# A change to a kernel

A Trainium2 kernel in raw Bass. Each change is traced through the code before it is run; then its result is given, and at the end why.

## The inputs

From the reference program:

~~~python
kernel_name = 'mk_metaformer_d2_conv_nchw96_d6ddd1'
~~~

The reference program's inputs, by name, type and shape:

~~~text
x: float32 [32, 96, 56, 56]
L0_conv_w_exp: float32 [576, 96]
L0_conv_g1: float32 [576]
L0_conv_b1: float32 [576]
L0_conv_m1: float32 [576]
L0_conv_v1: float32 [576]
L0_conv_w_dw: float32 [576, 1, 3, 3]
L0_conv_g2: float32 [576]
L0_conv_b2: float32 [576]
L0_conv_m2: float32 [576]
L0_conv_v2: float32 [576]
L0_conv_w_se1: float32 [24, 576]
L0_conv_b_se1: float32 [24]
L0_conv_w_se2: float32 [576, 24]
L0_conv_b_se2: float32 [576]
L0_conv_w_proj: float32 [96, 576]
L0_conv_g3: float32 [96]
L0_conv_b3: float32 [96]
L0_conv_m3: float32 [96]
L0_conv_v3: float32 [96]
L0_ffn_W1: float32 [384, 96]
L0_ffn_b1: float32 [384]
L0_ffn_W2: float32 [96, 384]
L0_ffn_b2: float32 [96]
L1_conv_w1: float32 [96, 96]
L1_conv_b1: float32 [96]
L1_conv_w21: float32 [96, 96]
L1_conv_b21: float32 [96]
L1_conv_w22: float32 [96, 96]
L1_conv_b22: float32 [96]
L1_conv_w3: float32 [96, 96]
L1_conv_b3: float32 [96]
L1_conv_gn1_w: float32 [96]
L1_conv_gn1_b: float32 [96]
L1_conv_gn2_w: float32 [96]
L1_conv_gn2_b: float32 [96]
L1_ffn_W1: float32 [384, 96]
L1_ffn_b1: float32 [384]
L1_ffn_W2: float32 [96, 384]
L1_ffn_b2: float32 [96]
~~~

## The kernel

This version passes the check below. Parts that the changes do not touch are left out, as marked.

~~~python
import concourse.bass as bass
from concourse import mybir
fp32, fp16, fp8, i32 = mybir.dt.float32, mybir.dt.float16, mybir.dt.float8e5, mybir.dt.int32
ALU = mybir.AluOpType
ACT = mybir.ActivationFunctionType
NIMG, C, HH, WW = 32, 96, 56, 56
NPOS = HH * WW
ROWS = 7
NT = HH // ROWS
TW = ROWS * WW
MID, SEH = 576, 24
NCH = MID // 128
CW = MID - NCH * 128
NCK = NCH + 1
PW = WW + 2
TAPS = 9
HALF = HH // 2
NT4 = HALF // ROWS
HID, NHC = 4 * C, 4 * C // 128
# ... lines 20 to 28 left out
RING = 3
def weave(*lists):
    at = [((n + 0.5) / len(x), j, s) for j, x in enumerate(lists) for n, s in enumerate(x)]
    return [s for _, _, s in sorted(at, key=lambda a: a[:2])]
def lagged(first, second, lag):
    out = []
    for t in range(NT + lag):
        if t < NT:
            out += first(t)
        if t >= lag:
# ... lines 39 to 133 stand in the diff
    WEXP = sb("w_exp", [C, MID], fp32)
    BN = sb("bn", [128, 8, NCK], fp32)
    SCB = sb("bn_affine", [128, 4, NCK], fp32)
    WDW = sb("w_dw", [128, NCK, TAPS], fp32)
    BSE2 = sb("b_se2", [128, NCK], fp32)
    WP = sb("w_proj", [128, NCK, C], fp32)
    WPS = sb("w_proj_gated", [128, NCK, C], fp32)
    SE1 = sb("w_se1", [128, NCK, SEH], fp32)
# ... lines 142 to 144 left out
    B3 = sb("bn3_bias", [C, 1], fp32)
    DG = sb("w_dw_diag", [128, TAPS, 128], fp32)
    CEN = sb("centering", [C, C], fp32)
# ... lines 148 to 150 left out
    VL1 = sb("v_l1", [C, 8], fp32)
    W3S = sb("w3_scaled", [C, C], fp32)
    W1Q = sb("w1_q", [C, 2, HID], fp8)
# ... lines 154 to 160 stand in the diff
    Y = {th: sb(f"rstd_{th}", [VR, VW], fp32) for th in "ab"}
    TMP = {th: sb(f"newton_{th}", [VR, VW], fp32) for th in "ab"}
    ST = sb("bn_stats", [C, NT, 6], fp32)
    GN = sb("gn_small", [C, 12], fp32)
    AG_M, AG_V, MU, DV, EV, GV, GY, GT, GA, GC, GM, B3C = range(12)
    banks = [nc.alloc_psum_tensor(f"bank{n}", [128, 512], fp32) for n in range(4)]
    ring, small = banks[:RING], banks[3]
    PB = nc.alloc_psum_tensor("b_banks", [128, 4, 512], fp32)
    VPS = {"a": small[0:C, 0:VW], "b": small[0:C, 128:128 + VW]}
    SEP1, SEP2 = small[0:SEH, 256:257], small[:, 260:260 + NCK]
    GNP = PB[0:C, 3, 400:404]
    names = """weights_loaded late_loaded constants_ready setup_dve setup_pool
# ... lines 173 to 178 left out
        combos_done gelus_done pair_added gelus_added w3_scaled conv3_done conv3_added""".split()
    sem = {n: nc.alloc_semaphore(n) for n in names}
# ... lines 181 to 183 left out
    stored = [nc.alloc_semaphore(f"stored{t}") for t in range(NT)]
    N_EXP = NCH * NT + NT4 + 1
# ... lines 186 to 192 stand in the diff
        return max(count, 0) if isinstance(count, int) else count
    def settle(eng, i):
        if not isinstance(i, int):
            eng.sem_inc(sem["settled"], 1)
    def tile(buf, t, p=C):
        return buf[0:p, t * TW:(t + 1) * TW]
    def mid_rows(n, r, rows, lo=0, hi=128, c=1):
        return Hm[n][lo:hi, :].rearrange("p (h w) -> p h w", w=PW)[:, r:r + rows, c:c + WW]
    def g_rows(r, rows):
        a = (r + 1) * GP + 1
        return G[:, a:a + rows * GP].rearrange("p (h w) -> p h w", w=GP)[:, :, 0:WW]
    def rows(ap):
        return ap.rearrange("p (h w) -> p h w", w=WW)
    def wait_bank(pe, prev, m):
        if prev is None:
            return
        (name, *a), back = prev
# ... lines 210 to 215 stand in the diff
        elif name == "expand4":
            pe.wait_ge(sem["activated1"], at(N_ACT1 * i + ACT0[NCH] + a[0] + 1))
        elif name == "halo4":
            pe.wait_ge(sem["activated1"], at(N_ACT1 * i + ACT0[NCH] + NT4 + 2))
        elif name == "dw4":
            pe.wait_ge(sem["activated2_4"], at(NT4 * i + a[0] + 1))
        elif name == "proj":
            pe.wait_ge(sem["layer0_done"], at(NT * i + a[0] + 1))
    def gpsimd_newton(y, v, tmp, s, base):
        n = 0
        for _ in range(3):
# ... lines 227 to 240 left out
    def vector_seed(y, v, s, base):
        nc.vector.wait_ge(sem[s], at(base + 1))
        nc.vector.tensor_scalar(y.bitcast(i32), v.bitcast(i32), 1, None, ALU.logical_shift_right)\
            .then_inc(sem[s], 1)
# ... lines 245 to 252 stand in the diff
            dram = var_dram_a if th == "a" else var_dram_b
            sp.dma_start(dram.rearrange("(r c) -> r c", c=VW), Y[th][:, :])\
                .then_inc(sem[f"rstd_stored_{th}"], 16)
            sp.wait_ge(sem[f"rstd_stored_{th}"], at(16 * count))
            settle(sp, i)
        def rstd_in(th, t, q, norm_before):
            buf = (RA if th == "a" else RB)[t % 2]
            sp.wait_ge(sem[f"normed_{th}"], at(norm_before))
            dram = var_dram_a if th == "a" else var_dram_b
            sp.dma_start(buf[:, :], dram[t * TW:(t + 1) * TW].partition_broadcast(C))\
# ... lines 263 to 270 stand in the diff
                rstd_out("a", NEWT * (n + 1), n + 1, None)
                sp.wait_ge(sem["layer0_done"], at(NT * a))
                settle(sp, i)
            elif name == "norm_a":
# ... lines 275 to 284 stand in the diff
                sp.wait_ge(sem["normed_b"], at(NT * q))
                rstd_out("b", NEWT * (q + 1), q + 1, None)
            elif name == "norm":
                L, t = arg
                rstd_in("b", t, None, NT * (3 * b + L) + t - 1)
            elif name == "shift":
                t = arg[0]
                sp.wait_ge(sem["gelu1_done"], at(NT // 2 * b + min((ROWS * t + ROWS) // (2 * ROWS) + 1, NT // 2)))
# ... lines 293 to 307 left out
            elif name == "proj":
                t = arg[0]
                if t == 0:
                    sp.wait_ge(sem["s_stored"], at(16 * NT * (a + 1)))
# ... lines 312 to 318 left out
            elif name == "add" and arg[0] == 1:
                t = arg[1]
# ... lines 321 to 327 stand in the diff
    def load_s(sp, a, t):
# ... lines 329 to 336 stand in the diff
            for j in range(VT):
                r = VT * t + j
# ... lines 339 to 344 stand in the diff
                if t == 0:
                    pe.wait_ge(sem["x_loaded"], at(16 * (n + 1)))
                wait_bank(pe, prev, i)
                mm(ring[bank][0:C, 0:TW], CEN[:, :], tile(XA, t), start=True, stop=True)\
                    .then_inc(sem["centered_a"], 1)
            elif name == "var_a":
                t = arg[0]
                if t == 0:
                    pe.wait_ge(sem["seed_a"], at(3 * n))
                    pe.wait_ge(sem["seed_b"], at(9 * b + 4))
                pe.wait_ge(sem["squared_a"], at(NT * n + t + 1))
                var_rows("a", t, SQA[t % 2])
            elif name == "expand":
# ... lines 358 to 361 left out
                wait_bank(pe, prev, i)
                mm(ring[bank][:, 0:TW], WEXP[:, 128 * k:128 * k + 128], tile(XCA, t), start=True, stop=True)\
                    .then_inc(sem["expanded"], 1)
            elif name == "expand4":
                t = arg[0]
                wait_bank(pe, prev, i)
                for h in range(2):
                    last = mm(ring[bank][CW * h:CW * h + CW, 0:TW], WEXP[:, 128 * NCH:MID],
                              tile(XCA, NT4 * h + t), start=True, stop=True)
                last.then_inc(sem["expanded"], 1)
            elif name == "halo4":
                wait_bank(pe, prev, i)
                for h, r in enumerate((HALF, HALF - 1)):
                    last = mm(ring[bank][CW * h:CW * h + CW, 0:WW], WEXP[:, 128 * NCH:MID],
                              XCA[:, r * WW:(r + 1) * WW], start=True, stop=True)
                last.then_inc(sem["expanded"], 1)
            elif name == "dw4":
                t = arg[0]
# ... lines 380 to 399 stand in the diff
                for k in range(NCK):
                    last = mm(SEP2[:, k:k + 1], SE2[:, 128 * k:128 * k + 128], S1[:, :], start=True, stop=True)
                last.then_inc(sem["se_matmul"], 1)
            elif name == "proj":
# ... lines 404 to 406 left out
                wait_bank(pe, prev, i)
                o = ring[bank][0:C, 0:TW]
                for k in range(NCH):
                    mm(o, WPS[:, k, :], tile(ACC[k], t, 128), start=(k == 0), stop=False)
                h = t // NT4
                mm(o, WPS[CW * h:CW * h + CW, NCH, :],
                   ACC4[CW * h:CW * h + CW, (t % NT4) * TW:(t % NT4 + 1) * TW], start=False, stop=True)\
                    .then_inc(sem["projected"], 1)
# ... lines 415 to 444 stand in the diff
                pe.wait_ge(sem["up_evacuated"], at(NT * (2 * b + f) + t))
                pe.wait_ge(sem["normed_b"], at(NT * (3 * b + 2 * f) + t + 1))
                settle(pe, i)
                for c in range(NHC):
                    last = mm(PB[:, c, 0:TW], W1Q[:, f, 128 * c:128 * c + 128], tile(XN8, t),
                              start=True, stop=True)
                last.then_inc(sem["up_done"], 1)
            elif name == "down":
                f, t = arg
                pe.wait_ge(sem["down_evacuated"], at(NT * (2 * b + f) + t))
                pe.wait_ge(sem["quantised"], at(NT * (2 * b + f) + t + 1))
                settle(pe, i)
                for c in range(NHC):
                    last = mm(PB[0:C, 3, 0:TW], W2Q[:, f, c, :], Q8[t % 2][:, c, :],
                              start=(c == 0), stop=(c == NHC - 1))
                last.then_inc(sem["down_done"], 1)
# ... lines 461 to 467 stand in the diff
            elif name == "gn":
                q = 2 * b + arg[0]
                for n_, col in ((1, AG_M), (4, EV)):
                    pe.wait_ge(sem["gn_vector"], at(GN_V * q + n_))
                    mm(GNP[:, n_ // 4:n_ // 4 + 1], MEAN[:, :], GN[:, col:col + 1], start=True, stop=True)\
                        .then_inc(sem["gn_matmul"], 1)
            elif name == "gn_weights":
# ... lines 475 to 477 left out
            elif name == "combo":
                t = arg[0]
                pe.wait_ge(shifted[t % 2], at(16 * N_SHIFT * (NT // 2 * b + t // 2 + 1)))
                for p in range(2):
# ... lines 482 to 485 left out
                    for v in range(2):
                        last = mm(rows(PB[0:C, 2 * p + v, 0:TW]), WL1[:, 1 + p, :],
                                  SH[t % 2][:, 2 * p + v, :].rearrange("p (h w) -> p h w", w=GP)[:, :, 0:WW],
                                  start=True, stop=True)
                    last.then_inc(sem["combos_done"], 1)
            elif name == "conv3":
                t = arg[0]
# ... lines 493 to 503 stand in the diff
            f(xc, src, ACT.Copy)
            f(sq, src, ACT.Square).then_inc(sem[s], 1)
        for (name, *arg), bank, _ in steps:
            if name == "center_a":
# ... lines 508 to 512 left out
                act.wait_ge(sem["centered_a"], at(NT * n + t + 1))
                center_out(ring[bank][0:C, 0:TW], tile(XCA, t), SQA[t % 2][:, :], "squared_a")
# ... lines 515 to 534 stand in the diff
            elif name == "halo4":
                act.wait_ge(sem["expanded"], at(N_EXP * a + MM0[NCH] + NT4 + 1))
                for h, r in enumerate((2 + HALF, 1)):
                    lo, hi = CW * h, CW * h + CW
                    f(mid_rows(0, r, 1, lo, hi), rows(ring[bank][lo:hi, 0:WW]), ACT.Silu,
# ... lines 540 to 559 stand in the diff
                f(S1[:, :], SEP1, ACT.Silu, scale=1.0 / NPOS, bias=BSE1[:, :]).then_inc(sem["se_scalar"], 1)
            elif name == "se3":
                act.wait_ge(sem["se_vector"], at(3 * a + 1))
# ... lines 563 to 572 stand in the diff
                act.wait_ge(sem["quantised"], at(q - 1))
                act.wait_ge(sem["up_done"], at(q + 1))
                f(Y16[t % 2][:, :, :], PB[:, 0:NHC, 0:TW], ACT.Copy).then_inc(sem["up_evacuated"], 1)
# ... lines 576 to 583 left out
            elif name == "down":
# ... lines 585 to 588 left out
                f(Y2[t % 2][:, :], PB[0:C, 3, 0:TW], ACT.Copy).then_inc(sem["down_evacuated"], 1)
# ... lines 590 to 596 left out
            elif name == "gelu1":
# ... lines 598 to 600 left out
                r = g_rows(2 * ROWS * u, 2 * ROWS)
                f(r, r, ACT.Gelu, scale=GN[:, GA:GA + 1], bias=GN[:, GC:GC + 1]).then_inc(sem["gelu1_done"], 1)
# ... lines 603 to 614 stand in the diff
            dve.wait_ge(sem[f"rstd_{th}"], at(NEWT * q))
            dve.wait_ge(sem[f"rstd_stored_{th}"], at(16 * q))
            s = f"seed_{th}"
            v.tensor_scalar(V[th][:, :], VPS[th][0:VR, :], 1.0 / C, eps, ALU.mult, ALU.add).then_inc(sem[s], 1)
            vector_seed(Y[th][:, :], V[th][:, :], s, 3 * q)
        for (name, *arg), bank, _ in steps:
            if name == "rstd_a":
                seed("a", n, EPS_LNC)
            elif name == "norm_a":
                t = arg[0]
                dve.wait_ge(rstd_loaded["a"][t % 2], at(16 * (NT // 2 * n + t // 2 + 1)))
# ... lines 626 to 646 stand in the diff
            elif name == "se2":
                dve.wait_ge(sem["se_matmul"], at(2 * a + 2))
                v.tensor_tensor(GATE[:, 0, :], SEP2, BSE2[:, :], ALU.add).then_inc(sem["se_vector"], 1)
            elif name == "se3":
                dve.wait_ge(sem["se_scalar"], at(2 * a + 2))
                v.tensor_scalar(GATE[:, 2, :], GATE[:, 1, :], 0.5, 0.5, ALU.mult, ALU.add)\
                    .then_inc(sem["se_vector"], 1)
                dve.wait_ge(sem["se_vector"], at(3 * a + 2))
                dve.wait_ge(sem["projected"], at(NT * a))
                v.tensor_tensor(WPS[:, :, :], WP[:, :, :],
                                GATE[:, 2, :].unsqueeze(2).to_broadcast([128, NCK, C]), ALU.mult)\
# ... lines 658 to 667 stand in the diff
                seed("b", 3 * b + arg[0], EPS_B[arg[0]])
            elif name == "norm":
                L, t = arg
                if L == 1:
                    dve.wait_ge(rstd_loaded["b"][t % 2], at(16 * (NT // 2 * (3 * b + L) + t // 2 + 1)))
                    v.tensor_tensor(tile(XCB, t), tile(XCB, t), RB[t % 2][:, :], ALU.mult)\
                        .then_inc(sem["normed_b"], 1)
                else:
                    dve.wait_ge(sem["up_done"], at(NT * (2 * b + L // 2)))
                    dve.wait_ge(rstd_loaded["b"][t % 2], at(16 * (NT // 2 * (3 * b + L) + t // 2 + 1)))
                    settle(dve, i)
                    v.tensor_tensor(tile(XN8, t), tile(XCB, t), RB[t % 2][:, :], ALU.mult, saturate=False)\
                        .then_inc(sem["normed_b"], 1)
            elif name == "quant":
                g, t = arg
                q = NT * (2 * b + g) + t
                dve.wait_ge(sem["up_evacuated"], at(q + 1))
                for c in range(NHC):
                    last = v.tensor_scalar(Y16[t % 2][:, c, :], Y16[t % 2][:, c, :], B1Q[:, g, c:c + 1], 0.0,
                                           ALU.add, ALU.max)
                last.then_inc(sem["biased"], 1)
            elif name == "add":
                g, t = arg
                q = NT * (2 * b + g) + t
                dve.wait_ge(sem["down_evacuated"], at(q + 1))
# ... lines 693 to 697 left out
            elif name == "conv1":
                t = arg[0]
                dve.wait_ge(sem["conv1_evacuated"], at(NT * b + t + 1))
                v.bn_stats(ST[:, t, :], g_rows(ROWS * t, ROWS)).then_inc(sem["stats_done"], 1)
            elif name == "gn":
# ... lines 703 to 713 left out
                v.bn_aggr(GN[:, AG_M:AG_V + 1], ST[:, :, :]).then_inc(sem["gn_vector"], 1)
# ... lines 715 to 718 left out
                v.scalar_tensor_tensor(out=col(EV), in0=col(DV), scalar=col(DV), in1=col(AG_V),
                                       op0=ALU.mult, op1=ALU.add).then_inc(sem["gn_vector"], 1)
# ... lines 721 to 724 left out
            elif name == "gn_weights":
                dve.wait_ge(sem["gn_pool"], at(GN_P * (2 * b + 2)))
                v.tensor_scalar(W3S[:, :], WL1[:, 3, :], GN[:, GA:GA + 1], None, ALU.mult)\
                    .then_inc(sem["w3_scaled"], 1)
                dve.wait_ge(sem["gn_matmul"], at(5 * (b + 1)))
                v.tensor_tensor(GN[:, B3C:B3C + 1], GNP[:, 2:3], VL1[:, 3:4], ALU.add)\
# ... lines 731 to 749 stand in the diff
                th, q = ("a", n) if name == "rstd_a" else ("b", 3 * b + arg[0])
                pool.wait_ge(sem[f"seed_{th}"], at(3 * (q + 1)))
                gpsimd_newton(Y[th][:, :], V[th][:, :], TMP[th][:, :], f"rstd_{th}", NEWT * q)
            elif name == "norm_a":
                t = arg[0]
                pool.wait_ge(sem["normed_a"], at(NT * n + t + 1))
                g.tensor_tensor(tile(XA, t), tile(XA, t), tile(XCA, t), ALU.add).then_inc(sem["xplus_a"], 1)
            elif name == "gn":
                q = 2 * b + arg[0]
                base = GN_P * q
                if arg[0]:
                    pool.wait_ge(sem["gelu1_done"], at(NT // 2 * (b + 1)))
                else:
                    pool.wait_ge(sem["w3_scaled"], at(2 * b))
                pool.wait_ge(sem["gn_vector"], at(GN_V * (q + 1)))
                def col(c):
                    return GN[:, c:c + 1]
                gpsimd_newton(col(GY), col(GV), col(GT), "gn_pool", base)
                pool.wait_ge(sem["gn_pool"], at(base + NEWT))
                gain = VL1[:, 4 + 2 * arg[0]:5 + 2 * arg[0]]
                offset = VL1[:, 5 + 2 * arg[0]:6 + 2 * arg[0]]
                g.tensor_tensor(col(GA), col(GY), gain, ALU.mult).then_inc(sem["gn_pool"], 1)
                pool.wait_ge(sem["gn_pool"], at(base + NEWT + 1))
                g.tensor_tensor(col(GT), col(GA), col(MU), ALU.mult).then_inc(sem["gn_pool"], 1)
                pool.wait_ge(sem["gn_pool"], at(base + NEWT + 2))
                g.tensor_tensor(col(GC), offset, col(GT), ALU.subtract).then_inc(sem["gn_pool"], 1)
# ... lines 776 to 788 stand in the diff
             (SE2[:, :], w["w_se2"]), (BSE1[:, :], w["b_se1"]), (BN3[:, :], w["bn3"]),
             (bn3_rows, w["bn3_gv"].partition_broadcast(128)), (WL1[:, :, :], w["w_l1"]),
             (VL1[:, :], w["v_l1"]), (w1_raw, w["w1"]), (w2_raw, w["w2"]), (b1_raw, w["b1"]),
             (b2_raw, w["b2"])]
    n_pool_setup = 9
    rv, ry, rt = (ACC[2][:, 256 * n:256 * n + 2 * NCK + 1 + C] for n in range(3))
    q8_tmp = Q8[0][:, 0, 0:2 * NHC]
    q8_tmp2 = Q8[1][0:C, 0, 0:2]
    def setup_vector(dve):
# ... lines 798 to 811 left out
        for _ in range(3):
# ... lines 813 to 835 left out
        then(v.tensor_copy(q8_tmp2, b2_raw, saturate=False))
        v.tensor_copy(B2Q[:, :], q8_tmp2).then_inc(sem["constants_ready"], 1)
        dve.wait_ge(sem["constants_ready"], 1)
    def setup_gpsimd(pool):
        g = nc.gpsimd
        g.memset(CEN[:, :], -1.0 / C).then_inc(sem["setup_pool"], 1)
# ... lines 842 to 851 left out
        g.memset(Hm[1][:, :], 0.0).then_inc(sem["setup_pool"], 1)
# ... lines 853 to 878 stand in the diff
            for dst, src in loads:
                sp.dma_start(dst, src).then_inc(sem["weights_loaded"], 16)
            run(sp, sync_steps)
            for t in range(NT):
                sp.wait_ge(stored[t], 16 * NIMG)
        @block.gpsimd
        def _(pool):
            setup_gpsimd(pool)
            pool.wait_ge(sem["constants_ready"], 1)
            run(pool, gpsimd_steps)
        @block.vector
        def _(dve):
# ... lines 891 to 894 left out
        def _(act):
            act.wait_ge(sem["constants_ready"], 1)
# ... lines 897 to 899 left out
        def _(pe):
            pe.wait_ge(sem["constants_ready"], 1)
            pe.wait_ge(sem["late_loaded"], 1)
            run(pe, tensor_steps)
def kernel(**inputs):
# ... lines 905 to 908 left out
    def chunks(v):
        full = v[:NCH * 128].reshape(NCH, 128, *v.shape[1:])
        last = np.concatenate([v[NCH * 128:]] * 2)[None]
# ... lines 912 to 938 left out
    var_a = nc.dram_tensor("rstd_row_a", (NPOS,), fp32).ap()
# ... lines 940 to 943 left out
~~~

## The check

Each version is built for the chip and then run in the instruction-level simulator with its race detector on. The run must end, and the outputs must be finite and agree with the reference within bounds. A version can fail by a data race, a semaphore race, a deadlock, NaN or inf, wrong values, a read of memory that it has not written, or a refusal by the build. The simulator fills memory that was never written with NaN and refuses most reads of bytes that still belong to an earlier tile.

## Change 1, to the kernel above

~~~diff
--- before.py
+++ after.py
@@ -39,95 +39,103 @@
             out += second(t - lag)
     return out
 def schedule(do_a, do_b, do_next):
-    dw = [[("dw", k, j) for j in range(TAPS)] if do_a else [] for k in range(NCH)]
-    silu2 = [[("silu2", k)] if do_a else [] for k in range(NCH)]
+    def halves(k):
+        return [("dw", k, h, j) for h in range(2) for j in range(TAPS)] if do_a else []
+    dw0, dw1, dw2, dw3 = (halves(k) for k in range(NCH))
+    dw0 = dw0[TAPS:]
+    next_dw = [("dw", 0, 0, j) for j in range(TAPS)] if do_next else []
+    silu2 = [[("silu2", k, h) for h in range(2)] if do_a else [] for k in range(NCH)]
     expand = [[("expand", k, t) for t in range(NT)] if do_a else [] for k in range(NCH)]
     expand4 = [("pad4",)] + [("expand4", t) for t in range(NT4)] + [("halo4",)] if do_a else []
-    dw4 = [("dw4", t) for t in range(NT4)] if do_a else []
+    dw4 = [s for t in range(NT4) for s in (("dw4", t), ("dw4_more", t, 3), ("dw4_more", t, 6))] if do_a else []
     se = [("se1",), ("se2",), ("se3",)] if do_a else []
-    proj = [("proj", t) for t in range(NT)] if do_a else []
-    def ln(n):
-        return lagged(lambda t: [("center", n, t)], lambda t: [("var", n, t)], 1) + [("rstd", n)]
-    def norm(n):
-        return [("norm", n, t) for t in range(NT)]
     def ffn(f):
         n = 2 * f
+        lags = 3 if f else 5
         return [[("norm", n, t), ("up", f, t)] * (t < NT) + [("quant", f, t - 1)] * (1 <= t <= NT)
-                + [("down", f, t - 2)] * (2 <= t <= NT + 1) + [("add", f, t - 3)] * (t >= 3)
-                for t in range(NT + 3)]
+                + [("down", f, t - 2)] * (2 <= t <= NT + 1) + [("add", f, t - 3)] * (3 <= t <= NT + 2)
+                + ([("center", 1, t - 4)] * (4 <= t <= NT + 3) + [("var", 1, t - 5)] * (t >= 5)) * (f == 0)
+                for t in range(NT + lags)]
     b = do_b
-    next_ln = lagged(lambda t: [("center_a", t)], lambda t: [("var_a", t)], 1) + [("rstd_a",)] if do_next else []
+    next_ln = lagged(lambda t: [("center_a", t)], lambda t: [("var_a", t)], 1) if do_next else []
     next_expand = lagged(lambda t: [("norm_a", t)], lambda t: [("expand", 0, t)], 1) if do_next else []
-    f0 = sum(ffn(0), []) if b else []
+    f0 = ffn(0) if b else [[]] * (NT + 5)
     f1 = ffn(1) if b else [[]] * (NT + 3)
-    conv1 = lagged(lambda t: [("norm", 1, t)], lambda t: [("conv1", t)], 1) if b else []
+    conv1 = lagged(lambda t: [("norm", 1, t)], lambda t: [("conv1", t)], 1)
     combos = [("gelu1", 0)] + [s for t in range(NT) for s in
                                ([("gelu1", t // 2 + 1)] if t % 2 == 0 and t // 2 + 1 < NT // 2 else [])
                                + [("shift", t)] + ([("combo", t - 1)] if t else [])
-                               + ([("sum", t - 2)] if t > 1 else [])] \
-        + [("combo", NT - 1), ("sum", NT - 2), ("sum", NT - 1)]
-    combos = combos if b else []
+                               + ([("sum", t - 3)] if t > 2 else [])] \
+        + [("combo", NT - 1), ("sum", NT - 3), ("sum", NT - 2), ("sum", NT - 1)]
     ln2 = []
     for t in range(NT + 2):
         ln2 += [("conv3", t)] * (t < NT) + [("center", 2, t - 1)] * (1 <= t <= NT) + [("var", 2, t - 2)] * (t > 1)
-    ln2 = ln2 + [("rstd", 2)] if b else []
-    def if_b(x):
-        return x if b else []
-    out = [("load_x",)] if do_next else []
-    out += weave(dw[0][:4], if_b(ln(0)))
-    out += weave(expand[1], dw[0][4:6])
-    out += weave(dw[0][6:], f0[:10])
-    out += silu2[0]
-    out += weave(expand4, dw[1][:1], f0[10:18])
-    out += weave(dw4[:3], dw[1][1:4], f0[18:])
-    out += weave(dw[1][4:7], if_b(ln(1)))
-    out += weave(dw4[3:] + expand[2], dw[1][7:])
-    out += silu2[1]
-    out += weave(dw[2][:3], conv1)
-    out += if_b([("gn", 0)])
-    out += weave(expand[3], dw[2][3:5])
-    out += weave(dw[2][5:], combos)
-    out += if_b([("gn", 1)])
-    out += silu2[2]
-    out += weave(next_ln, dw[3][:3])
-    out += if_b([("gn_weights",)])
-    out += weave(ln2, dw[3][3:6])
-    out += weave(next_expand, dw[3][6:])
-    out += silu2[3] + f1[0] + f1[1] + se
-    for t in range(2, NT + PROJ_LAG):
-        out += f1[t] if t < NT + 3 else []
-        out += proj[t - PROJ_LAG:t - PROJ_LAG + 1] if t >= PROJ_LAG else []
-    return out
-PROJ_LAG = 4
-USES_RING = ("center_a", "expand", "expand4", "halo4", "dw4", "proj")
+    def if_b(*x):
+        return list(x) if b else []
+    def flat(groups):
+        return sum(groups, [])
+    out = if_b(("rstd", 0))
+    out += weave(expand[1], dw0[:6]) + silu2[0][:1]
+    out += weave(flat(f0[:2]), dw0[6:])
+    out += silu2[0][1:] + ([("load_x",)] if do_next else [])
+    out += weave(flat(f0[2:6]), expand4, dw1[:5])
+    out += weave(flat(f0[6:]), dw1[5:12], dw4[:7])
+    out += if_b(("rstd", 1))
+    out += weave(dw1[12:16], dw4[7:])
+    out += weave(conv1 if b else [], dw1[16:], expand[2])
+    out += if_b(("gn", 0))
+    out += weave(expand[3], dw2[:4])
+    out += weave(combos if b else [], dw2[4:17], next_ln)
+    out += if_b(("gn", 1))
+    out += [("rstd_a",)] if do_next else []
+    out += silu2[1] + dw2[17:] + silu2[2][:1] + dw3[:2]
+    out += if_b(("gn_weights",))
+    out += weave(ln2 if b else [], dw3[2:8])
+    out += if_b(("rstd", 2))
+    out += silu2[2][1:] + weave(dw3[8:], next_expand)
+    out += silu2[3] + f1[0] + se[:1] + f1[1] + se[1:]
+    tail = []
+    for t in range(NT + 2):
+        tail += [("proj", t)] * (t < NT) + [("center", 0, t - 1)] * (1 <= t <= NT) + [("var", 0, t - 2)] * (t > 1)
+    tail = weave(tail if do_a else [], flat(f1[2:]))
+    return out + tail[:-12] + weave(tail[-12:], next_dw)
+USES_RING = ("center_a", "center", "expand", "expand4", "halo4", "dw4", "proj")
 def with_ring(steps, before):
     users = list(before)
     out = []
     for s in steps:
         if s[0] in USES_RING:
-            prev = users[-RING] if len(users) >= RING else None
-            out.append((s, len(users) % RING, prev))
-            users.append((s, 0))
+            prev = users[-RING][:2] if len(users) >= RING else None
+            bank = (users[-1][2] + 1) % RING if users else 0
+            out.append((s, bank, prev))
+            users.append((s, 0, bank))
+        elif s[0] == "dw4_more":
+            held = [u for u in users[-RING:] if u[0] == ("dw4", s[1])]
+            out.append((s, held[0][2], None))
         else:
             out.append((s, None, None))
-    return out, [(s, 1) for s, _ in users]
+    return out, [(s, 1, bank) for s, _, bank in users[-RING:]]
 def program(nc, x, w, out, s_dram, var_dram_a, var_dram_b):
     sb = nc.alloc_sbuf_tensor
-    XA = sb("x_a", [C, NPOS], fp32)
+    X = [sb(f"x{n}", [C, NPOS], fp32) for n in range(2)]
     XCA = sb("xc_a", [C, NPOS], fp32)
     Hm = [sb(f"mid{n}", [128, PW * PW], fp32) for n in range(2)]
     ACC = [sb(f"conv{k}", [128, NPOS], fp32) for k in range(NCH)]
     ACC4 = sb("conv4", [128, HALF * WW], fp32)
     SQA = [sb(f"sq_a{n}", [C, TW], fp32) for n in range(2)]
     RA = [sb(f"r_a{n}", [C, TW], fp32) for n in range(2)]
-    XB = sb("x_b", [C, NPOS], fp32)
     XCB = sb("xc_b", [C, NPOS], fp32)
     XN8 = sb("xn8", [C, NPOS], fp8)
     G = sb("g", [C, GLEN], fp32)
     SH = [sb(f"shifted{n}", [C, 4, SW], fp32) for n in range(2)]
-    T = [sb(f"gelus{n}", [C, 2, TW], fp32) for n in range(2)]
-    Y16 = [sb(f"hidden{n}", [128, NHC, TW], fp16) for n in range(2)]
-    Q8 = [sb(f"hidden8_{n}", [128, NHC, TW], fp8) for n in range(2)]
+    n16, n8 = NHC * TW, NHC * TW // 2
+    HB = sb("hidden", [128, n16 + n8], fp32)
+    hidden16 = HB[:, 0:n16].bitcast(fp16).rearrange("p (r c n) -> p r c n", r=2, c=NHC)
+    hidden8 = HB[:, n16:n16 + n8].bitcast(fp8).rearrange("p (r c n) -> p r c n", r=2, c=NHC)
+    Y16 = [hidden16[:, n, :, :] for n in range(2)]
+    Q8 = [hidden8[:, n, :, :] for n in range(2)]
+    T0 = sb("gelus", [C, 4 * TW], fp32)
+    T = [buf[0:C, 0:4 * TW].rearrange("p (k v n) -> p k v n", k=2, v=2) for buf in (T0, HB)]
     Y2 = [sb(f"ffn_out{n}", [C, TW], fp16) for n in range(2)]
     SQB = [sb(f"sq_b{n}", [C, TW], fp32) for n in range(2)]
     RB = [sb(f"r_b{n}", [C, TW], fp32) for n in range(2)]
@@ -154,7 +162,7 @@
     W2Q = sb("w2_q", [128, 2, NHC, C], fp8)
     B1Q = sb("b1_q", [128, 2, NHC], fp32)
     B2Q = sb("b2_q", [C, 2], fp32)
-    SUMS = sb("pool_sums", [128, NCH + NT4], fp32)
+    SUMS = sb("pool_sums", [128, 2 * NCH + NT4], fp32)
     S1 = sb("se_hidden", [SEH, 1], fp32)
     GATE = sb("gate", [128, 3, NCK], fp32)
     V = {th: sb(f"var_{th}", [VR, VW], fp32) for th in "ab"}
@@ -186,7 +194,7 @@
     N_ACT1 = NCH * NT + NT4 + 2
     MM0 = (0, NT, 2 * NT + NT4 + 1, 3 * NT + NT4 + 1, 2 * NT)
     ACT0 = (0, NT, 2 * NT + NT4 + 2, 3 * NT + NT4 + 2, 2 * NT)
-    N_DW = NCH * TAPS
+    N_DW = NCH * 2 * TAPS
     N_SHIFT = 9
     GN_V, GN_P = 7, NEWT + 3
     def at(count):
@@ -210,6 +218,9 @@
         i = m - back
         if name == "center_a":
             pe.wait_ge(sem["squared_a"], at(NT * (i + 1) + a[0] + 1))
+        elif name == "center":
+            L, t = a
+            pe.wait_ge(sem["squared_b"], at(NT * (3 * i if L == 0 else 3 * (i - 1) + L) + t + 1))
         elif name == "expand":
             k, t = a
             pe.wait_ge(sem["activated1"], at(N_ACT1 * (i + (k == 0)) + ACT0[k] + t + 1))
@@ -245,8 +256,9 @@
         nc.vector.wait_ge(sem[s], at(base + 2))
         nc.vector.tensor_scalar(y.bitcast(i32), y.bitcast(i32), -1.0, RSQRT_SEED, ALU.mult, ALU.add)\
             .then_inc(sem[s], 1)
-    def sync_steps(sp, steps, i):
+    def sync_steps(sp, steps, i, parity):
         a, b, n = i, i - 1, i + 1
+        XA, XB = X[parity], X[1 - parity]
         has_next = any(s[0][0] == "norm_a" for s in steps)
         def rstd_out(th, base_newton, count, m_norm):
             sp.wait_ge(sem[f"rstd_{th}"], at(base_newton))
@@ -263,8 +275,11 @@
                 .then_inc(rstd_loaded[th][t % 2], 16)
         for (name, *arg), _, _ in steps:
             if name == "load_x":
-                sp.wait_ge(sem["s_stored"], at(16 * NT * n))
-                settle(sp, i)
+                for t in range(NT):
+                    sp.wait_ge(stored[t], at(16 * b))
+                    settle(sp, i)
+                if parity == 0 and isinstance(i, int):
+                    sp.wait_ge(sem["constants_ready"], 1)
                 sp.dma_start(XA[:, :], x[n, :, :]).then_inc(sem["x_loaded"], 16)
             elif name == "rstd_a":
                 sp.wait_ge(sem["normed_a"], at(NT * n))
@@ -275,10 +290,10 @@
                 t = arg[0]
                 rstd_in("a", t, None, NT * n + t - 1 if t >= 2 else 0)
                 if t >= 2:
-                    store_s(sp, n, t - 2)
+                    store_s(sp, n, t - 2, XA)
                 if t == NT - 1:
-                    store_s(sp, n, t - 1)
-                    store_s(sp, n, t)
+                    store_s(sp, n, t - 1, XA)
+                    store_s(sp, n, t, XA)
             elif name == "rstd":
                 L = arg[0]
                 q = 3 * b + L
@@ -321,7 +336,7 @@
                 sp.wait_ge(sem["ffn_added"], at(2 * NT * b + NT + t + 1))
                 settle(sp, i)
                 sp.dma_start(out[b, :, t * TW:(t + 1) * TW], tile(XB, t)).then_inc(stored[t], 16)
-    def store_s(sp, n, t):
+    def store_s(sp, n, t, XA):
         sp.wait_ge(sem["xplus_a"], at(NT * n + t + 1))
         settle(sp, n)
         sp.dma_start(s_dram[n, :, t * TW:(t + 1) * TW], tile(XA, t)).then_inc(sem["s_stored"], 16)
@@ -329,8 +344,9 @@
         sp.wait_ge(sem["layer0_done"], at(NT * a + t - 1 if t >= 2 else 0))
         settle(sp, a)
         sp.dma_start(RA[t % 2][:, :], s_dram[a, :, t * TW:(t + 1) * TW]).then_inc(s_loaded[t % 2], 16)
-    def tensor_steps(pe, steps, i):
+    def tensor_steps(pe, steps, i, parity):
         a, b, n = i, i - 1, i + 1
+        XA, XB = X[parity], X[1 - parity]
         has_next = any(s[0][0] == "norm_a" for s in steps)
         mm = nc.tensor.matmul
         def var_rows(th, t, sq):
@@ -339,6 +355,12 @@
                 last = mm(VPS[th], ROW[:, VR - 1 - r:VR - 1 - r + C], sq[:, j * VW:(j + 1) * VW],
                           start=(r == 0), stop=(r == VR - 1))
             last.then_inc(sem[f"varsummed_{th}"], 1)
+        def taps4(bank, t, first):
+            for j in range(first, first + 3):
+                dy, dx = divmod(j, 3)
+                last = mm(ring[bank][:, 0:TW], DG[:, j, :], mid_rows(0, 1 + ROWS * t + dy, ROWS, c=dx),
+                          start=(j == 0), stop=(j == TAPS - 1))
+            return last
         for (name, *arg), bank, prev in steps:
             if name == "center_a":
                 t = arg[0]
@@ -380,20 +402,21 @@
                 pe.wait_ge(sem["activated1"], at(N_ACT1 * a + ACT0[NCH] + NT4 + 2))
                 pe.wait_ge(sem["pads_cleared"], at(2 * (a + 1)))
                 wait_bank(pe, prev, i)
-                for j in range(TAPS):
-                    dy, dx = divmod(j, 3)
-                    last = mm(ring[bank][:, 0:TW], DG[:, j, :], mid_rows(0, 1 + ROWS * t + dy, ROWS, c=dx),
-                              start=(j == 0), stop=(j == TAPS - 1))
-                last.then_inc(sem["convolved4"], 1)
+                taps4(bank, t, 0)
+            elif name == "dw4_more":
+                t, j = arg
+                last = taps4(bank, t, j)
+                if j + 3 == TAPS:
+                    last.then_inc(sem["convolved4"], 1)
             elif name == "se1":
-                pe.wait_ge(sem["activated2"], at(NCH * (a + 1)))
+                pe.wait_ge(sem["activated2"], at(2 * NCH * (a + 1)))
                 pe.wait_ge(sem["activated2_4"], at(NT4 * (a + 1)))
                 pe.wait_ge(sem["seed_b"], at(9 * b + 7))
                 if has_next:
                     pe.wait_ge(sem["seed_a"], at(3 * n + 1))
-                for j in range(NCH + NT4):
-                    last = mm(SEP1, SE1[:, min(j, NCH), :], SUMS[:, j:j + 1], start=(j == 0),
-                              stop=(j == NCH + NT4 - 1))
+                for j in range(2 * NCH + NT4):
+                    last = mm(SEP1, SE1[:, min(j // 2, NCH), :], SUMS[:, j:j + 1], start=(j == 0),
+                              stop=(j == 2 * NCH + NT4 - 1))
                 last.then_inc(sem["se_matmul"], 1)
             elif name == "se2":
                 pe.wait_ge(sem["se_scalar"], at(2 * a + 1))
@@ -415,30 +438,22 @@
             elif name == "center":
                 L, t = arg
                 if L == 0:
-                    pe.wait_ge(sem["layer0_done"], at(NT * b + t + 1))
+                    pe.wait_ge(sem["layer0_done"], at(NT * a + t + 1))
                 elif L == 1:
                     pe.wait_ge(sem["ffn_added"], at(2 * NT * b + t + 1))
                 else:
                     pe.wait_ge(sem["conv3_added"], at(NT * b + t + 1))
-                if L == 2:
-                    if t >= 2:
-                        pe.wait_ge(sem["squared_b"], at(NT * (3 * b + L) + t - 1))
-                elif t >= 4:
-                    pe.wait_ge(sem["squared_b"], at(NT * (3 * b + L) + t - 3))
-                else:
-                    f = 2 * b + (L == 1)
-                    pe.wait_ge(sem["up_evacuated"], at(NT * f))
-                    pe.wait_ge(sem["down_evacuated"], at(NT * f))
-                bk = t % 4 if L < 2 else 2 + t % 2
-                mm(PB[0:C, bk, 0:TW], CEN[:, :], tile(XB, t), start=True, stop=True)\
+                wait_bank(pe, prev, i)
+                mm(ring[bank][0:C, 0:TW], CEN[:, :], tile(XB if L else XA, t), start=True, stop=True)\
                     .then_inc(sem["centered_b"], 1)
             elif name == "var":
                 L, t = arg
-                if t == 0:
-                    pe.wait_ge(sem["seed_b"], at(3 * (3 * b + L)))
-                    if L == 2 and has_next:
+                q = 3 * b + L if L else 3 * a
+                if t == 0:
+                    pe.wait_ge(sem["seed_b"], at(3 * q))
+                    if L != 1 and has_next:
                         pe.wait_ge(sem["seed_a"], at(3 * n + 1))
-                pe.wait_ge(sem["squared_b"], at(NT * (3 * b + L) + t + 1))
+                pe.wait_ge(sem["squared_b"], at(NT * q + t + 1))
                 var_rows("b", t, SQB[t % 2])
             elif name == "up":
                 f, t = arg
@@ -461,7 +476,10 @@
             elif name == "conv1":
                 t = arg[0]
                 pe.wait_ge(sem["normed_b"], at(NT * (3 * b + 1) + t + 1))
-                pe.wait_ge(sem["squared_b"], at(NT * (3 * b + 1) + t + 5)) if t < 4 else \
+                if t == 0:
+                    pe.wait_ge(sem["up_evacuated"], at(NT * (2 * b + 1)))
+                    pe.wait_ge(sem["down_evacuated"], at(NT * (2 * b + 1)))
+                elif t >= 4:
                     pe.wait_ge(sem["conv1_evacuated"], at(NT * b + t - 3))
                 mm(PB[0:C, t % 4, 0:TW], WL1[:, 0, :], tile(XCB, t), start=True, stop=True)\
                     .then_inc(sem["conv1_done"], 1)
@@ -493,11 +511,11 @@
                 if t == 0:
                     pe.wait_ge(sem["w3_scaled"], at(2 * (b + 1)))
                     pe.wait_ge(sem["gelus_done"], at(2 * NT * (b + 1)))
-                if t >= 2:
-                    pe.wait_ge(sem["conv3_added"], at(NT * b + t - 1))
-                mm(PB[0:C, t % 2, 0:TW], W3S[:, :], tile(XCB, t), start=True, stop=True)\
+                if t >= 4:
+                    pe.wait_ge(sem["conv3_added"], at(NT * b + t - 3))
+                mm(PB[0:C, t % 4, 0:TW], W3S[:, :], tile(XCB, t), start=True, stop=True)\
                     .then_inc(sem["conv3_done"], 1)
-    def scalar_steps(act, steps, i):
+    def scalar_steps(act, steps, i, parity):
         a, b, n = i, i - 1, i + 1
         f = nc.scalar.activation
         def center_out(src, xc, sq, s):
@@ -515,20 +533,18 @@
             elif name == "expand":
                 k, t = arg
                 m = n if k == 0 else a
-                if t == 0:
-                    if k == 0:
-                        act.wait_ge(sem["convolved"], at(N_DW * m - TAPS))
-                    elif k == 2:
-                        act.wait_ge(sem["convolved4"], at(NT4 * (m + 1)))
-                    else:
-                        act.wait_ge(sem["convolved"], at(N_DW * m + TAPS * (k - 1)))
+                if k == 2:
+                    act.wait_ge(sem["convolved4"], at(NT4 * (m + 1)))
+                elif t in (0, NT4 - 1):
+                    before = N_DW * m + TAPS * 2 * (k - 2) if k == 3 else N_DW * (m - 1) + TAPS * 2 * (k + 2)
+                    act.wait_ge(sem["convolved"], at(before + TAPS * (1 if t == 0 else 2)))
                 act.wait_ge(sem["expanded"], at(N_EXP * m + MM0[k] + t + 1))
                 f(mid_rows(k % 2, 1 + ROWS * t, ROWS), rows(ring[bank][:, 0:TW]), ACT.Silu,
                   scale=SCB[:, 0, k:k + 1], bias=SCB[:, 2, k:k + 1]).then_inc(sem["activated1"], 1)
             elif name == "expand4":
                 t = arg[0]
                 if t == 0:
-                    act.wait_ge(sem["convolved"], at(N_DW * a + TAPS))
+                    act.wait_ge(sem["convolved"], at(N_DW * a + 2 * TAPS))
                 act.wait_ge(sem["expanded"], at(N_EXP * a + MM0[NCH] + t + 1))
                 f(mid_rows(0, 2 + ROWS * t, ROWS), rows(ring[bank][:, 0:TW]), ACT.Silu,
                   scale=SCB[:, 0, NCH:NCK], bias=SCB[:, 2, NCH:NCK]).then_inc(sem["activated1"], 1)
@@ -540,20 +556,21 @@
                       scale=SCB[lo:hi, 0, NCH:NCK], bias=SCB[lo:hi, 2, NCH:NCK])\
                         .then_inc(sem["activated1"], 1)
             elif name == "silu2":
-                k = arg[0]
-                if k == 0:
+                k, h = arg
+                if k == 0 and h == 0:
                     act.wait_ge(sem["se_matmul"], at(2 * a))
-                act.wait_ge(sem["convolved"], at(N_DW * a + TAPS * (k + 1)))
-                f(ACC[k][:, :], ACC[k][:, :], ACT.Silu, scale=SCB[:, 1, k:k + 1], bias=SCB[:, 3, k:k + 1],
-                  accum_out=SUMS[:, k:k + 1]).then_inc(sem["activated2"], 1)
-            elif name == "dw4":
+                act.wait_ge(sem["convolved"], at(N_DW * a + TAPS * (2 * k + h + 1)))
+                acc = ACC[k][:, h * HALF * WW:(h + 1) * HALF * WW]
+                f(acc, acc, ACT.Silu, scale=SCB[:, 1, k:k + 1], bias=SCB[:, 3, k:k + 1],
+                  accum_out=SUMS[:, 2 * k + h:2 * k + h + 1]).then_inc(sem["activated2"], 1)
+            elif name == "dw4_more" and arg[1] + 3 == TAPS:
                 t = arg[0]
                 if t == 0:
                     act.wait_ge(sem["projected"], at(NT * a))
                     act.wait_ge(sem["se_matmul"], at(2 * a))
                 act.wait_ge(sem["convolved4"], at(NT4 * a + t + 1))
                 f(tile(ACC4, t, 128), ring[bank][:, 0:TW], ACT.Silu, scale=SCB[:, 1, NCH:NCK],
-                  bias=SCB[:, 3, NCH:NCK], accum_out=SUMS[:, NCH + t:NCH + t + 1])\
+                  bias=SCB[:, 3, NCH:NCK], accum_out=SUMS[:, 2 * NCH + t:2 * NCH + t + 1])\
                     .then_inc(sem["activated2_4"], 1)
             elif name == "se1":
                 act.wait_ge(sem["se_matmul"], at(2 * a + 1))
@@ -563,10 +580,12 @@
                 f(GATE[:, 1, :], GATE[:, 0, :], ACT.Tanh, scale=0.5).then_inc(sem["se_scalar"], 1)
             elif name == "center":
                 L, t = arg
-                act.wait_ge(sem["varsummed_b"], at(NT * (3 * b + L) + t - 1))
-                act.wait_ge(sem["centered_b"], at(NT * (3 * b + L) + t + 1))
-                bk = t % 4 if L < 2 else 2 + t % 2
-                center_out(PB[0:C, bk, 0:TW], tile(XCB, t), SQB[t % 2][:, :], "squared_b")
+                q = 3 * b + L if L else 3 * a
+                if L == 0:
+                    act.wait_ge(sem["normed_b"], at(NT * (q - 1) + t + 1))
+                act.wait_ge(sem["varsummed_b"], at(NT * q + t - 1))
+                act.wait_ge(sem["centered_b"], at(NT * q + t + 1))
+                center_out(ring[bank][0:C, 0:TW], tile(XCB, t), SQB[t % 2][:, :], "squared_b")
             elif name == "up":
                 g, t = arg
                 q = NT * (2 * b + g) + t
@@ -603,12 +622,14 @@
             elif name == "combo":
                 t = arg[0]
                 for p in range(2):
-                    act.wait_ge(sem["gelus_added"] if p == 0 else sem["pair_added"], at(NT * b + t))
+                    act.wait_ge(sem["gelus_added"], at(NT * b + t - 1))
                     act.wait_ge(sem["combos_done"], at(2 * (NT * b + t) + p + 1))
-                    f(T[p][:, :, :], PB[0:C, 2 * p:2 * p + 2, 0:TW], ACT.Gelu, bias=VL1[:, 1 + p:2 + p])\
+                    f(T[t % 2][:, p, :, :], PB[0:C, 2 * p:2 * p + 2, 0:TW], ACT.Gelu, bias=VL1[:, 1 + p:2 + p])\
                         .then_inc(sem["gelus_done"], 1)
-    def vector_steps(dve, steps, i):
+    def vector_steps(dve, steps, i, parity):
         a, b, n = i, i - 1, i + 1
+        XA, XB = X[parity], X[1 - parity]
+        has_next = any(s[0][0] == "norm_a" for s in steps)
         v = nc.vector
         def seed(th, q, eps):
             dve.wait_ge(sem[f"varsummed_{th}"], at(NT * (q + 1)))
@@ -626,21 +647,23 @@
                 v.tensor_tensor(tile(XCA, t), tile(XCA, t), RA[t % 2][:, :], ALU.mult)\
                     .then_inc(sem["normed_a"], 1)
             elif name == "dw":
-                k, j = arg
+                k, h, j = arg
+                m = n if k == 0 and h == 0 else a
                 dy, dx = divmod(j, 3)
-                src = mid_rows(k % 2, dy, HH, c=dx)
-                acc = rows(ACC[k][:, :])
+                src = mid_rows(k % 2, HALF * h + dy, HALF, c=dx)
+                acc = rows(ACC[k][:, h * HALF * WW:(h + 1) * HALF * WW])
+                before = N_DW * m + TAPS * (2 * k + h)
                 if j == 0:
-                    dve.wait_ge(sem["activated1"], at(N_ACT1 * a + ACT0[k] + NT))
+                    dve.wait_ge(sem["activated1"], at(N_ACT1 * m + ACT0[k] + (NT if h else NT4 + 1)))
                     if k == 0:
-                        dve.wait_ge(sem["projected"], at(NT * a))
+                        dve.wait_ge(sem["projected"], at(NT * m if h else NT * (m - 1) + NT4))
                     v.tensor_scalar(acc, src, WDW[:, k, j:j + 1], None, ALU.mult).then_inc(sem["convolved"], 1)
                 else:
-                    dve.wait_ge(sem["convolved"], at(N_DW * a + TAPS * k + j))
+                    dve.wait_ge(sem["convolved"], at(before + j))
                     v.scalar_tensor_tensor(out=acc, in0=src, scalar=WDW[:, k, j:j + 1], in1=acc,
                                            op0=ALU.mult, op1=ALU.add).then_inc(sem["convolved"], 1)
             elif name == "pad4":
-                dve.wait_ge(sem["convolved"], at(N_DW * a + TAPS))
+                dve.wait_ge(sem["convolved"], at(N_DW * a + 2 * TAPS))
                 for h, r in enumerate((1, 2 + HALF)):
                     v.memset(Hm[0][CW * h:CW * h + CW, r * PW:(r + 1) * PW], 0.0)\
                         .then_inc(sem["pads_cleared"], 1)
@@ -658,10 +681,11 @@
                     .then_inc(sem["se_vector"], 1)
             elif name == "proj":
                 t = arg[0]
+                if t == 0 and has_next:
+                    dve.wait_ge(sem["s_stored"], at(16 * NT * (n + 1)))
                 dve.wait_ge(s_loaded[t % 2], at(16 * (NT // 2 * a + t // 2 + 1)))
-                dve.wait_ge(stored[t], at(16 * a))
                 dve.wait_ge(sem["projected"], at(NT * a + t + 1))
-                v.scalar_tensor_tensor(out=tile(XB, t), in0=ring[bank][0:C, 0:TW], scalar=B3[:, :],
+                v.scalar_tensor_tensor(out=tile(XA, t), in0=ring[bank][0:C, 0:TW], scalar=B3[:, :],
                                        in1=RA[t % 2][:, :], op0=ALU.add, op1=ALU.add)\
                     .then_inc(sem["layer0_done"], 1)
             elif name == "rstd":
@@ -731,19 +755,17 @@
                     .then_inc(sem["w3_scaled"], 1)
             elif name == "sum":
                 t = arg[0]
-                dve.wait_ge(sem["pair_added"], at(NT * b + t + 1))
-                v.tensor_tensor(tile(XCB, t), T[0][:, 0, :], T[0][:, 1, :], ALU.add)\
-                    .then_inc(sem["gelus_added"], 1)
                 dve.wait_ge(sem["gelus_added"], at(NT * b + t + 1))
                 v.bn_stats(ST[:, t, :], tile(XCB, t)).then_inc(sem["stats_done"], 1)
             elif name == "conv3":
                 t = arg[0]
                 dve.wait_ge(sem["conv3_done"], at(NT * b + t + 1))
-                v.scalar_tensor_tensor(out=tile(XB, t), in0=PB[0:C, t % 2, 0:TW], scalar=GN[:, B3C:B3C + 1],
+                v.scalar_tensor_tensor(out=tile(XB, t), in0=PB[0:C, t % 4, 0:TW], scalar=GN[:, B3C:B3C + 1],
                                        in1=tile(XB, t), op0=ALU.add, op1=ALU.add)\
                     .then_inc(sem["conv3_added"], 1)
-    def gpsimd_steps(pool, steps, i):
+    def gpsimd_steps(pool, steps, i, parity):
         a, b, n = i, i - 1, i + 1
+        XA, XB = X[parity], X[1 - parity]
         g = nc.gpsimd
         for (name, *arg), _, _ in steps:
             if name in ("rstd_a", "rstd"):
@@ -776,13 +798,17 @@
             elif name == "combo":
                 t = arg[0]
                 pool.wait_ge(sem["gelus_done"], at(2 * (NT * b + t + 1)))
-                g.tensor_tensor(T[0][:, :, :], T[0][:, :, :], T[1][:, :, :], ALU.add)\
+                gl = T[t % 2]
+                g.tensor_tensor(gl[:, 0, :, :], gl[:, 0, :, :], gl[:, 1, :, :], ALU.add)\
                     .then_inc(sem["pair_added"], 1)
-    w1_raw = XB[:, 0:2 * HID].rearrange("p (f n) -> p f n", f=2)
+                pool.wait_ge(sem["pair_added"], at(NT * b + t + 1))
+                g.tensor_tensor(tile(XCB, t), gl[:, 0, 0, :], gl[:, 0, 1, :], ALU.add)\
+                    .then_inc(sem["gelus_added"], 1)
+    w1_raw = X[0][:, 0:2 * HID].rearrange("p (f n) -> p f n", f=2)
     w2_raw = ACC[0][:, 0:2 * NHC * C].rearrange("p (f c n) -> p f c n", f=2, c=NHC)
     bn3_rows = ACC[0][:, 600:600 + 2 * C]
     b1_raw = ACC[0][:, 1000:1000 + 2 * NHC].rearrange("p (f c) -> p f c", f=2)
-    b2_raw = XB[:, 1000:1002]
+    b2_raw = X[0][:, 1000:1002]
     ident = ACC[1][:, 0:128]
     loads = [(WEXP[:, :], w["w_exp"]), (BN[:, :, :], w["bn"]), (WDW[:, :, :], w["w_dw"]),
              (BSE2[:, :], w["b_se2"]), (WP[:, :, :], w["w_proj"]), (SE1[:, :, :], w["w_se1"]),
@@ -853,26 +879,25 @@
         pool.wait_ge(sem["setup_pool"], n_pool_setup)
         g.memset(ROW[:, VR - 1:VR], 1.0).then_inc(sem["late_loaded"], 1)
         pool.wait_ge(sem["late_loaded"], 1)
-    parts = {
-        "first": with_ring(schedule(False, False, True), [])[0],
-    }
-    expand0_tail = [(s, 1) for s, r, _ in parts["first"] if r is not None][-RING:]
-    n_first = sum(r is not None for _, r, _ in parts["first"])
-    parts["first"] = [(s, None if r is None else (r - n_first) % RING, p) for s, r, p in parts["first"]]
-    parts["second"], tail = with_ring(schedule(True, False, True), expand0_tail)
-    parts["third"], tail = with_ring(schedule(True, True, True), tail[-RING:])
-    parts["loop"], tail = with_ring(schedule(True, True, True), tail[-RING:])
-    assert sum(r is not None for _, r, _ in parts["loop"]) % RING == 0
-    parts["last_a"], tail = with_ring(schedule(True, True, False), tail[-RING:])
-    parts["last_b"], _ = with_ring(schedule(False, True, False), tail[-RING:])
+    parts = {}
+    parts["first"], tail = with_ring(schedule(False, False, True), [])
+    parts["second"], tail = with_ring(schedule(True, False, True), tail)
+    parts["third"], tail = with_ring(schedule(True, True, True), tail)
+    bank = tail[-1][2]
+    parts["loop"], tail = with_ring(schedule(True, True, True), tail)
+    assert tail[-1][2] == bank
+    parts["last_a"], tail = with_ring(schedule(True, True, False), tail)
+    parts["last_b"], _ = with_ring(schedule(False, True, False), tail)
     def run(eng, steps_of):
-        steps_of(eng, parts["first"], -1)
-        steps_of(eng, parts["second"], 0)
-        steps_of(eng, parts["third"], 1)
-        with eng.Fori(2, NIMG - 1) as i:
-            steps_of(eng, parts["loop"], i)
-        steps_of(eng, parts["last_a"], NIMG - 1)
-        steps_of(eng, parts["last_b"], NIMG)
+        steps_of(eng, parts["first"], -1, 1)
+        steps_of(eng, parts["second"], 0, 0)
+        steps_of(eng, parts["third"], 1, 1)
+        steps_of(eng, parts["loop"], 2, 0)
+        with eng.Fori(3, NIMG - 2, 2) as i:
+            steps_of(eng, parts["loop"], i, 1)
+            steps_of(eng, parts["loop"], i + 1, 0)
+        steps_of(eng, parts["last_a"], NIMG - 1, (NIMG - 1) % 2)
+        steps_of(eng, parts["last_b"], NIMG, NIMG % 2)
     with nc.Block() as block:
         @block.sync
         def _(sp):
~~~

### Trace

1. Hunks in order.
- `schedule`: dw is split into halves and half 0 of the next image moves to the tail. dw4 is cut into three parts, center/var 1 fold into `ffn(0)`, and center/var 0 sit beside proj.
- `with_ring`: banks carry across parts, and center joins the ring.
- Buffers: `XA`/`XB` become `X[2]` chosen by parity; Y16, Q8 and `T[1]` share `HB`; SUMS gets 12 columns.
- Sync: `load_x` waits on `stored` instead of `s_stored`, and `store_s` takes XA.
- Tensor: `taps4`, se1, center/var counts, conv1 and conv3 banks.
- Scalar: expand, silu2, center and combo waits.
- Vector: dw halves, proj into XA, sum. Gpsimd: combo writes XCB.
- `run`: i=2 is peeled, and the loop takes pairs.

2. Constants: NT=8, NCH=4, NT4=4, TW=392, CW=64, N_DW=72, N_ACT1=38. Space: Y16 4704 + Q8 2352 + T 6272 = 13328 bytes before; HB 1764\*4=7056 plus T0 1568\*4=6272 gives 13328 after. SUMS adds 16 bytes. `T[1]` needs 1568 columns of HB's 1764. Space closes.

3. Does a dw half read rows not yet written? Half 0 reads buffer rows 0..29, so its data reaches row 28, in tile 4; the wait is `ACT0[k] + NT4 + 1` = 5 tiles. Half 1 waits for 8. Overwriting: expand tile 3 covers buffer rows 22..28, and row 28 is also read by half 1; `t in (0, NT4 - 1)` waits for both halves at t=3. For k=3, `before` is 72m+18 (dw1); for k=0 it is 72(m-1)+36 (dw2). The convolved order is image n half 0 after all 72n of the earlier images, matching `N_DW * m`.

4. ACC reuse: next-image half 0 waits for `projected` at 8(m-1)+4, so proj tiles 0..3 have read ACC[0]'s first 1568 columns. Half 1 waits 8m. SUMS: `min(j // 2, NCH)` maps j=0..7 to 0..3 and 8..11 to 4. Both match.

5. Can `held` be empty, or can a ring wait hang inside a split dw4? With b, `f0[6:]` has 29 steps and `dw4[:7]` falls at 2.07, 6.21, 10.36, 14.5, 18.64, 22.79, 26.93 on that scale. Centers 2..7 fall at 5.5, 12.5, 17.5, 21.5, 24.5, 26.5. Between dw4 0 and its last part there is one center, and for dw4 1 there are two, so it is still in the last three users. Center 6 reuses that bank after 22.79. dw4 2 finishes without ring users in between. The loop has 32 expand users and 9 expand4, halo4 and dw4 users, summing as 32+4+1+4, plus 8 proj, 8 center_a and 24 center = 81, divisible by 3; the assert holds. (The breakdown is 41+40.)

6. Does center 0 overwrite XCB before norm 2 reads it? ACT waits `normed_b` at 8(q-1)+t+1. In the tail, norm (2,7) is at 24.5/35=0.70 and center (0,7) at 21.5/24=0.90; center (0,3) at 0.44 follows norm 3 at 0.13. No cycle.

7. Small bank: var 0 waits seed_b 9a, and seed_a 3n+1 when there is a next image. `SEP2` is read before WPS is formed, which proj and thus center 0 follow. var_a waits seed_b 9b+4, later than the rstd 0 seed. No collision there.

8. `HB` reuse: ACT's `T[1]` write at t=1 follows `combos_done`, behind PE's down matmuls; the Trainium skill states that MATMULs complete in program order. The later Y16 write follows pool's `gelus_added` through bn_stats, gn, w3_scaled, conv3 and norm. T's two slots wait for `gelus_added` 8b+t-1, covering t-2. Pool waits `pair_added` between its two adds.

9. conv3 uses four PB banks with `conv3_added` 8b+t-3 from t=4. Bank 3 also holds GNP, and `w3_scaled` 2(b+1) follows its DVE read. conv1 at t=0 waits for up and down evacuations. Both close.

10. X parity. Iteration i loads image i+1 into X[i%2], stores it plus xc to `s_dram`, then proj writes image i's result there; iteration i+1 reads it as XB. Start: i=-1 loads X[1], and i=0 loads X[0] after `constants_ready`, protecting `w1_raw`. The pairs run i=3..30, then last_a is 31. proj at t=0 waits for `s_stored` 16\*8\*(n+1) when there is a next image, so the store out of XA has ended.

11. Who orders the output store from X[i%2] before its reuse? In iteration i-1 that buffer is XB, read by `sp.dma_start(out[b, :, ...], tile(XB, t)).then_inc(stored[t], 16)` for image i-2. In iteration i, `load_x` waits `stored[t]` at 16(i-1), covering images 0..i-2; x_loaded and s_stored pass that order to DVE. A middle trip, i=4, needs 48 for images 0..2: closed.

12. What about the trip without load_x, last_a at i=31? `schedule(True, True, False)` drops `load_x`. XA = X[1]. Iteration 30 has XB = X[1] and stores out[29] from it. DVE proj in last_a writes `tile(XA, t)`, that same buffer. The removed line was `dve.wait_ge(stored[t], at(16 * a))`. What remains is `if t == 0 and has_next` (false), `s_loaded` and `projected`. Iteration 30's load_x asked only 16\*29 = 464, images 0..28; out[29] brings it to 480. The next wait on `stored` is SP's final `16 * NIMG`.

13. Could `s_loaded` stand in, as load_s is issued by SP after those stores? Its increments count its own DMA only. The Trainium skill says DMAs on one queue start in order while only the completion semaphore gives ordering, and completion is not FIFO per issuing engine. That page also says a later descriptor's completion implies earlier ones on that same SDMA engine finished reading; but s_loaded is a load to 96 partitions spread over engines like the store, so hardware would likely be safe in practice, while no semaphore states the order. SP's `ffn_added` wait ahead of the store concerns work before the store. So the DVE write and DMA read of X[1] stay unordered by any semaphore.

14. Weighing: dw halves, ring, HB and small bank close. The met fault is the missing `stored` wait in last_a, a write-after-read on X[1]. In time the store probably ends long before, so values would come out right; a detector based on ordering should report it. The forecast is a data race, with doubt over whether the detector counts queue order as ordering.

Verdict before the run: it fails with a data race (chance of passing: 30 in 100).

### Result

The version passed the check.

## Why change 1 passed

A near version deadlocked:

~~~text
DeadlockException: Deadlock detected!
simulate(): machine quiescent with 22 timeline(s) still parked — deadlock:
  core 0 I-11465: parked on SemWait { wait: SyncWait { sync_type: semaphore, id: 113, ant_name: Some("normed_a"), wait_mode: sem_ge_imm, wait_value: Some(4), wait_reg: None }, receive_overhead_ns: 12 }
  core 0 I-2037: parked on SemWait { wait: SyncWait { sync_type: semaphore, id: 113, ant_name: Some("normed_a"), wait_mode: sem_ge_imm, wait_value: Some(4), wait_reg: None }, receive_overhead_ns: 35 }
[cut]
~~~

From that version to this one:

~~~diff
--- before.py
+++ after.py
@@ -98,6 +98,6 @@
     for t in range(NT + 2):
         tail += [("proj", t)] * (t < NT) + [("center", 0, t - 1)] * (1 <= t <= NT) + [("var", 0, t - 2)] * (t > 1)
-    out += weave(tail if do_a else [], flat(f1[2:]))
-    return out[:-12] + weave(out[-12:], next_dw)
+    tail = weave(tail if do_a else [], flat(f1[2:]))
+    return out + tail[:-12] + weave(tail[-12:], next_dw)
 USES_RING = ("center_a", "center", "expand", "expand4", "halo4", "dw4", "proj")
 def with_ring(steps, before):
~~~

The riskiest point is where `next_dw` enters the order. `("dw", 0, 0, 0)` makes the Vector queue wait for `activated1` to count `NT4 + 1` = 5 expand tiles. Expand 4 needs `norm_a` 4, issued on that same queue, which the Trainium skill calls strict FIFO. So all of tiles 0 to 4's `norm_a` must be issued first.

The passing lines ensure it: `return out + tail[:-12] + weave(tail[-12:], next_dw)` weaves only into `tail`. In part "first" `tail` is empty, so the nine dw steps follow all of `next_expand`.

The near version wove into `out[-12:]`. With `do_a` and `do_b` false, those 12 steps are expand 1, norm_a 3, expand 2, norm_a 4 and on to expand 7. Dw 0 sits at 0.5/9 = 0.056, norm_a 3 at 1.5/12 = 0.125. Vector parks after norm_a 0 to 2, so `normed_a` stops at 3, and both printed waits want 4. At n = 0, Pool's `normed_a` wait for `norm_a` 3 is exactly 4. So is SP's in `rstd_in` for `norm_a` 5, where `NT * n + t - 1` is 4. The matmul of expand 3, whose wait is not printed, likely wants 4 too. The message does not say which two of these it prints. In the parts with `do_a`, both versions weave the same last 12 steps. The rule comes from code and skill page; the message confirms the count.

On a chip. No chip run of this version is shown, and a pass in the simulator leaves that open.

The trace in hindsight. Step 13 went wrong, and the data race forecast in step 14 rests on it. Step 12 holds: last_a has no `stored` wait that covers out[29]. But step 13 concluded that no semaphore orders out[29]'s store before proj's write. The Trainium skill says each engine's semaphore increment lands only after every earlier write from that SDMA engine, and that 96 partitions spread over all 16 engines. Both the store and `load_s` move 96 partitions on SP's queue, and proj waits for `s_loaded` in full, so by that page the store issued earlier has landed. Step 13 quoted the weaker sentence about reads instead. How the checker orders this pair is not shown; the passing version has it and drew no report.

No step ran part "first" in issue order. Step 3 closed `NT4 + 1` as a data question, and step 5 looked for hangs only in dw4. Listing Vector's steps for "first", norm_a 0 to 7 and then dw, would have closed the risk that broke the near version. The counts in steps 5 and 6 hold.

To carry over. When steps of the next iteration are woven into a schedule, list each engine's order for the prologue part where some lists are empty, and check that no in-order queue waits for work it issues later.
